# A change to a kernel

A Trainium2 kernel in raw Bass. Each change is traced through the code before it is run; then its result is given, and at the end why.

## The inputs

From the reference program:

~~~python
kernel_name = 'mk_prb_d4_jaxref_r8_78a222'
~~~

The reference program's inputs, by name, type and shape:

~~~text
L0_attn_x: float32 [2, 1024, 128]
L0_attn_Wq: float32 [128, 128]
L0_attn_bq: float32 [128]
L0_attn_Wdown: float32 [128, 32]
L0_attn_bdown: float32 [32]
L0_attn_Wup: float32 [32, 256]
L0_attn_bup: float32 [256]
L0_attn_Wout: float32 [128, 128]
L0_attn_bout: float32 [128]
L0_ffn_Ws: float32 [128, 8]
L0_ffn_bs: float32 [8]
L0_ffn_Wg: float32 [8, 128, 344]
L0_ffn_Wu: float32 [8, 128, 344]
L0_ffn_Wd: float32 [8, 344, 128]
L1_attn_W_in: float32 [128, 512]
L1_attn_conv_k: float32 [4, 128, 256]
L1_attn_conv_b: float32 [256]
L1_attn_W_x: float32 [256, 96]
L1_attn_W_dt: float32 [64, 256]
L1_attn_b_dt: float32 [256]
L1_attn_A_log: float32 [256, 16]
L1_attn_D: float32 [256]
L1_attn_W_out: float32 [256, 128]
L1_ffn_Wg: float32 [128, 16]
L1_ffn_w1: float32 [16, 128, 512]
L1_ffn_w2: float32 [16, 512, 128]
L2_attn_W_qkv: float32 [128, 384]
L2_attn_b_qkv: float32 [384]
L2_attn_W_proj: float32 [128, 128]
L2_attn_b_proj: float32 [128]
L2_ffn_gate_w: float32 [32, 128]
L2_ffn_w1: float32 [32, 128, 96]
L2_ffn_w3: float32 [32, 128, 96]
L2_ffn_w2: float32 [32, 96, 128]
L2_ffn_e_bias: float32 [32]
L3_attn_w_q: float32 [128, 1024]
L3_attn_w_k: float32 [128, 1024]
L3_attn_w_v: float32 [128, 1024]
L3_attn_w_o: float32 [1024, 128]
L3_ffn_hasher_w: float32 [32, 128]
L3_ffn_keys: float32 [32, 32]
L3_ffn_values_down: float32 [32, 128, 32]
L3_ffn_values_up: float32 [32, 32, 128]
L3_ffn_scale: float32 [1]
~~~

## The kernel

This version passes the check below. Parts that the changes do not touch are left out, as marked.

~~~python
from contextlib import ExitStack
import numpy as np
import concourse.bass as bass
from concourse import mybir
F32 = mybir.dt.float32
BF16 = mybir.dt.bfloat16
U32 = mybir.dt.uint32
ALU = mybir.AluOpType
ACT = mybir.ActivationFunctionType
AX = mybir.AxisListType
P = 128
D = 128
B = 2
T = 1024
NT = B * T
TILES = NT // P
CH = 512
NCH = NT // CH
# ... lines 19 to 22 left out
    def __init__(self, sem, base=0):
        self.sem, self.base, self.n = sem, base, 0
# ... lines 25 to 39 left out
    s.sb = lambda name, shape, dt=F32: s.ctx.enter_context(nc.sbuf_tensor(name + tag, shape, dt))
    def sem(name):
        handle = s.ctx.enter_context(nc.semaphore(name + tag))
        if g is not None:
            g.used.append(handle)
        return handle
    s.sem = sem
# ... lines 47 to 58 left out
def setup(nc, g, A):
    s = open_scope(nc, g)
    with s.ctx:
        loaded = s.sem("setup_loaded")
        copied = s.sem("setup_copied")
        block = s.ctx.enter_context(nc.Block())
        @block.sync
        def _(sp):
            sp.dma_start(g.x[:], A["x"].rearrange("(i p) d -> p i d", p=P)).then_inc(loaded, 16)
            sp.dma_start(g.ident[:], A["ident"]).then_inc(loaded, 16)
            sp.wait_ge(loaded, 32)
        @block.vector
        def _(dve):
            dve.wait_ge(loaded, 32)
            nc.vector.tensor_copy(g.identb[:], g.ident[:]).then_inc(copied, 1)
            dve.wait_ge(copied, 1)
def residual_norm(nc, g, first, last):
    s = open_scope(nc, g)
    ps = g.ps
    with s.ctx:
# ... lines 79 to 139 left out
        def _(act):
# ... lines 141 to 144 left out
            for q in range(1, 4, 2):
                act.wait_ge(xturned, q + 1)
                nc.scalar.copy(g.xnT[:, q * CH:(q + 1) * CH], ps[:, 4 + q, :]).then_inc(xcopied, 1)
# ... lines 148 to 158 left out
def head_mixing(nc, g, s, W):
    QB, KB = 6, 7
    ps = g.ps
# ... lines 162 to 205 left out
    outc = s.sem("hm_out_copied")
# ... lines 207 to 213 left out
    def scalar(act, i, step, late):
        if (step, late) in ((0, False), (1, False)):
            e = step
            act.wait_ge(projd, i * 2 + e)
            nc.scalar.copy(xs[:, e, :], g.xnT[:, bass.ds((i * 2 + e) * P, P)]).then_inc(staged, 1)
# ... lines 219 to 222 left out
        if (step, late) in ((4, True), (6, True)):
# ... lines 224 to 227 left out
            nc.scalar.activation(prob[:, e], less[:, e], ACT.Exp, scale=scale).then_inc(expd, 1)
        if (step, late) in ((9, False), (10, False)):
            e = step - 9
            act.wait_ge(turned, i * 2 + e + 1)
            nc.scalar.copy(oT[:, e, :], ps[:, KB, 0:P]).then_inc(tcopied, 1)
        if (step, late) in ((9, True), (10, True)):
            e = step - 9
            act.wait_ge(outd, i * 2 + e + 1)
            nc.scalar.activation(g.branchT[:, bass.ds((i * 2 + e) * P, P)], ps[:, QB, 384:512], ACT.Identity,
                                 bias=bout[:]).then_inc(outc, 1)
    def tensor(pe, i, step, late):
        if (step, late) in ((0, False), (1, True)):
# ... lines 240 to 242 left out
            if e == 0:
                pe.wait_ge(outc, i * 2)
# ... lines 245 to 251 left out
        if (step, late) in ((9, False), (10, False)):
            e = step - 9
            pe.wait_ge(normd, i * 2 + e + 1)
            nc.tensor.transpose(ps[:, KB, 0:P], norm[:, e, :], g.ident[:]).then_inc(turned, 1)
        if (step, late) in ((9, True), (10, True)):
            e = step - 9
            pe.wait_ge(tcopied, i * 2 + e + 1)
            pe.wait_ge(outc, i * 2 + e)
# ... lines 260 to 269 left out
    def gpsimd(pool):
        pool.wait_ge(loaded, ALL)
        with pool.Fori(0, TILES // 2) as i:
            for e in range(2):
# ... lines 274 to 290 left out
                pool.sem_inc(multp, 1)
# ... lines 292 to 300 left out
    def vector(dve, i, step, late):
# ... lines 302 to 320 left out
        for e in range(2):
# ... lines 322 to 334 left out
            if (step, late) == (8 + 2 * e, False):
                dve.wait_ge(vec, n + 3)
                dve.wait_ge(turned, i * 2)
                nc.vector.tensor_tensor(norm[:, e, :].rearrange("p (h d) -> p h d", d=HD), mixed[:, e],
                                        inv[:, e, :, None].to_broadcast([P, HEADS, HD]), ALU.mult).then_inc(normd, 1)
# ... lines 340 to 347 left out
def stage_heads(sp, nc, qk, Q, K, n, landed):
    b, h0 = n // 4, (n % 4) * 4
    for dst, which, terms in ((Q, 0, SPLIT_Q), (K, 1, SPLIT_K)):
        src = qk[which].rearrange("s (h j) n -> s j h n", j=HD)
        for t, part in enumerate(terms):
            sp.dma_start(dst[HD * t:HD * (t + 1), :, :],
                         src[part][:, bass.ds(h0, 4), bass.ds(b * T, T)]).then_inc(landed, 16)
def project_qkv(nc, g, qk, Vp, Q, K, landed, W, qscale):
    s = open_scope(nc, g)
    ps = g.ps
    with s.ctx:
# ... lines 359 to 378 left out
        def _(sp):
# ... lines 380 to 388 left out
            for j in range(2):
                sp.wait_ge(stored[j], 16 * NCH)
# ... lines 391 to 411 left out
        def _(act):
            with act.Fori(0, NCH) as c:
                for j in range(2):
                    act.wait_ge(wholed, c * 2 + (j + 1))
                    act.wait_ge(stored[j], c * 16)
                    nc.scalar.copy(parts[:, j, 0, :], whole[:, j, :]).then_inc(hi_done, 1)
                for j in range(2):
                    act.wait_ge(rest_done, c * 2 + (j + 1))
                    nc.scalar.copy(parts[:, j, 1, :], rest[:, j, :]).then_inc(mid_done, 1)
        @block.vector
        def _(dve):
# ... lines 423 to 427 left out
            with dve.Fori(0, NCH) as c:
                for j in range(2):
                    dve.wait_ge(product, c * 2 + (j + 1))
                    dve.wait_ge(lo_done, c * 2)
                    nc.vector.tensor_scalar(whole[:, j, :], ps[:, j, :], bias[:, j:j + 1], qscale if j == 0 else 1.0,
                                            ALU.add, ALU.mult).then_inc(wholed, 1)
# ... lines 434 to 439 left out
def column_softmax_attention(nc, g, qk, Vp, Q, K, landed, W, outT):
    s = open_scope(nc, g)
    ps = g.ps
    AV = 6
    UN = KT * QUAD
    RING = 3
    PR = 8
    with s.ctx:
# ... lines 448 to 479 left out
        def _(pool):
            pool.sem_inc(vd, VDL)
# ... lines 482 to 486 left out
            def divide(n, e):
                for jt in range(KT):
# ... lines 489 to 491 left out
                    nc.gpsimd.tensor_tensor(vdiv[:, jt % 2, :, 0:HD], V[e][:, jt],
                                            inv[:, jt % 2, :, None].to_broadcast([P, QUAD, HD]), ALU.mult).then_inc(vd, 1)
# ... lines 494 to 504 left out
        def _(pe):
            def scores(n, e, rnd, u):
# ... lines 507 to 511 left out
                bank = 2 * (u % RING)
# ... lines 513 to 544 left out
            pe.sem_inc(av, AVL)
# ... lines 546 to 555 left out
        def _(act):
            def exp(n, u):
# ... lines 558 to 561 left out
                bank = 2 * (u % RING)
# ... lines 563 to 565 left out
            def step(n, more):
# ... lines 567 to 572 left out
                nc.scalar.copy(dst, ps[:, AV:AV + 2, :].rearrange("p b n -> p (b n)")).then_inc(oc, 1)
            act.sem_inc(ex, EXL)
# ... lines 575 to 581 left out
        def _(dve):
# ... lines 583 to 589 left out
            def largest(n, u):
# ... lines 591 to 594 left out
                bank = 2 * (u % RING)
# ... lines 596 to 613 left out
def route(nc, g, W, combT, experts, top, kind, prefetch, meanwhile=None):
    s = open_scope(nc, g)
    ps = g.ps
    E = experts
    with s.ctx:
# ... lines 619 to 645 left out
        copied = s.sem("rt_copied")
# ... lines 647 to 663 left out
        def _(pe):
            pe.wait_ge(loaded, ALL)
            if kind == "keys":
                for c in range(NCH):
                    nc.tensor.matmul(ps[0:32, 1 + c, :], wh[:], g.xnT[:, c * CH:(c + 1) * CH], start=True, stop=True).then_inc(hashed, 1)
                pe.wait_ge(hcopied, NCH)
# ... lines 670 to 682 left out
        def _(act):
            if kind == "keys":
                for c in range(NCH):
                    act.wait_ge(hashed, c + 1)
                    nc.scalar.copy(hT[:, c * CH:(c + 1) * CH], ps[0:32, 1 + c, :]).then_inc(hcopied, 1)
# ... lines 688 to 690 left out
            else:
                act.wait_ge(ve, 2 + TILES)
                nc.scalar.activation(val[:], rest[:], ACT.Exp).then_inc(activ, 1)
# ... lines 694 to 696 left out
            for c in range(NCH):
                act.wait_ge(turned, c + 1)
                nc.scalar.copy(combT[0:3 * E, c * CH:(c + 1) * CH], ps[0:3 * E, 4 + c, :]).then_inc(copied, 1)
            act.wait_ge(copied, NCH)
        @block.vector
        def _(dve):
            done = Count(ve)
            wide = lambda t, k: t[:, :, k:k + 1].to_broadcast([P, TILES, E])
# ... lines 705 to 743 left out
            if kind == "keys":
                done.inc(nc.vector.tensor_scalar(inv[:], inv[:], scale[:, 0:1], None, ALU.mult))
                done.wait(dve)
            done.inc(nc.vector.tensor_tensor(val[:], pick[:], inv[:, :, None].to_broadcast([P, TILES, E]), ALU.mult))
# ... lines 748 to 755 left out
def gated_experts(nc, g, W, experts, hidden, top, kind, gated=True, add=False, add_xn=False, beside=None, meanwhile=None):
# ... lines 757 to 759 left out
    ps = g.ps
    GB, UB, CB, OB = 0, 2, 4, 5
    with s.ctx:
        combT = s.sb("combT", [P, NT], BF16)
        wg = s.sb("wg", [P, FT, P])
        wu = s.sb("wu", [P, FT, P]) if gated else None
# ... lines 766 to 770 left out
        todo = [("wg", wg), ("wd", wd), ("sel", sel)] + ([("wu", wu)] if gated else [])
# ... lines 772 to 776 left out
        route(nc, g, W, combT, experts, top, kind, load_weights, meanwhile)
# ... lines 778 to 786 left out
        summed = s.sem("ge_out_summed")
# ... lines 788 to 803 left out
        def _(pe):
            if side:
                pe.wait_ge(side.loaded, side.all_loaded)
            with pe.Fori(0, NCH) as c:
                where = bass.ds(c * CH, CH)
# ... lines 809 to 814 left out
                for f in range(FT):
# ... lines 816 to 822 left out
                    if gated:
                        nc.tensor.matmul(ps[:, UB + f % 2, :], wu[:, f, :], g.xnT[:, where], start=True, stop=True)
                    pe.wait_ge(hidd, n + f)
                    nc.tensor.matmul(ps[:, CB, :], sel[:, f, :], combT[:, where], start=True, stop=True).then_inc(up, 1)
# ... lines 827 to 832 left out
        def _(act):
            if side:
                act.wait_ge(side.loaded, side.all_loaded)
            with act.Fori(0, NCH) as c:
                n = c * FT
                for f in range(FT):
# ... lines 839 to 841 left out
                    act.wait_ge(gud if gated else hidd, n + (f - 1) if f >= 2 else n)
# ... lines 843 to 846 left out
        def _(dve):
            if side:
                dve.wait_ge(side.loaded, side.all_loaded)
            with dve.Fori(0, NCH) as c:
                n = c * FT
                where = bass.ds(c * CH, CH)
                for f in range(FT):
# ... lines 854 to 859 left out
                    if gated:
                        nc.vector.tensor_tensor(gu[:, f % 2, :], act_g[:, f % 2, :], ps[:, UB + f % 2, :], ALU.mult).then_inc(gud, 1)
                        dve.wait_ge(gud, n + (f + 1))
                    nc.vector.tensor_tensor(hid[:, f % 2, :], (gu if gated else act_g)[:, f % 2, :], ps[:, CB, :],
                                            ALU.mult).then_inc(hidd, 1)
# ... lines 865 to 869 left out
                if add or side:
                    nc.vector.tensor_tensor(g.branchT[:, where], g.branchT[:, where], ps[:, OB, :], ALU.add).then_inc(stored, 1)
                else:
                    nc.vector.tensor_copy(g.branchT[:, where], ps[:, OB, :]).then_inc(stored, 1)
                if add_xn:
                    dve.wait_ge(stored, c + 1)
                    nc.vector.tensor_tensor(g.branchT[:, where], g.branchT[:, where], g.xnT[:, where], ALU.add).then_inc(summed, 1)
            dve.wait_ge(stored, NCH)
            if add_xn:
                dve.wait_ge(summed, NCH)
DI, NS, DTR, TAPS = 256, 16, 64, 4
G = DI // P
PADT = T + TAPS - 1
DT_MIN, DT_MAX = 0.001, 0.1
# ... lines 884 to 890 stand in the diff
    with s.ctx:
        win, convk, convb, wxdt, wxbc, wdt, bdt = (t.weights[n] for n in ("win", "convk", "convb", "wxdt", "wxbc", "wdt", "bdt"))
        xs = s.sb("xs", [P, G, B * PADT])
        dtraw = s.sb("dtraw", [DTR, 2, CH])
        rest = s.sb("rest", [96, 2, CH])
        mid = s.sb("mid", [96, 2, CH], BF16)
        loaded, ALL = t.loaded, 16 * len(t.weights)
        cleared = s.sem("si_cleared")
        xsd, xsc = s.sem("si_xs"), s.sem("si_xs_copied")
        resd, resc = s.sem("si_res"), s.sem("si_res_silu")
        cvd, cvc = s.sem("si_conv"), s.sem("si_u")
# ... lines 902 to 907 stand in the diff
        @block.sync
        def _(sp):
# ... lines 910 to 915 stand in the diff
        @block.tensor
        def _(pe):
            pe.wait_ge(loaded, ALL)
            pe.wait_ge(cleared, 1)
            with pe.Fori(0, NCH) as c:
                here = bass.ds(c * CH, CH)
                pe.wait_ge(xsc, c)
                for k in range(G):
                    mm = nc.tensor.matmul(ps[:, XS + k, :], win[:, k, :], g.xnT[:, here], start=True, stop=True)
                mm.then_inc(xsd, 1)
                pe.wait_ge(dpc, c)
                for k in range(G):
                    mm = nc.tensor.matmul(ps[:, RES + k, :], win[:, G + k, :], g.xnT[:, here], start=True, stop=True)
                mm.then_inc(resd, 1)
                pe.wait_ge(xsc, c + 1)
                pe.wait_ge(cvc, c)
                for k in range(G):
                    for tap in range(TAPS):
                        mm = nc.tensor.matmul(ps[:, CV + k, :], convk[:, k, tap, :], xs[:, k, at(c, tap)],
                                              start=(tap == 0), stop=(tap == TAPS - 1))
# ... lines 936 to 941 stand in the diff
                for k in range(G):
                    mm = nc.tensor.matmul(ps[0:96, BCB, :], wxbc[:, k, :], t.uT[:, k, here], start=(k == 0), stop=(k == G - 1))
                mm.then_inc(prd, 1)
                pe.wait_ge(dtc, c + 1)
                pe.wait_ge(resc, c + 1)
                for k in range(G):
                    mm = nc.tensor.matmul(ps[:, RES + k, :], wdt[:, k, :], dtraw[:, 0, :], start=True, stop=True)
                mm.then_inc(dpd, 1)
# ... lines 950 to 957 stand in the diff
                nc.scalar.activation(t.uT[:, 0, here], ps[:, CV, :], ACT.Silu, bias=convb[:, 0:1])
                nc.scalar.activation(t.uT[:, 1, here], ps[:, CV + 1, :], ACT.Silu, bias=convb[:, 1:2]).then_inc(cvc, 1)
# ... lines 960 to 965 stand in the diff
            nc.gpsimd.memset(xs[:], 0.0).then_inc(cleared, 1)
            pool.wait_ge(table_cleared, 16 * ES)
            for i in range(TILES):
                nc.gpsimd.indirect_dma_start(dispatch, bass.IndirectOffsetOnAxis(ap=r.scatter[:, i:i + 1], axis=0),
                                             g.xn[:, i, :], None).then_inc(sent, 16)
            pool.wait_ge(sent, 16 * TILES)
        @block.vector
        def _(dve):
            dve.wait_ge(loaded, ALL)
            with dve.Fori(0, NCH) as c:
                here = bass.ds(c * CH, CH)
# ... lines 977 to 980 left out
                nc.vector.tensor_copy(t.bc[:, here], ps[0:96, BCB, :]).then_inc(bcs, 1)
                dve.wait_ge(bcs, n + 1)
                nc.vector.tensor_tensor(rest[:, 0, :], ps[0:96, BCB, :], t.bc[:, here], ALU.subtract).then_inc(bcs, 1)
                dve.wait_ge(bcs, n + 2)
                nc.vector.tensor_copy(mid[:, 0, :], rest[:, 0, :]).then_inc(bcs, 1)
                dve.wait_ge(bcs, n + 3)
                nc.vector.tensor_copy(t.bc[32:64, here], mid[32:64, 0, :]).then_inc(bcs, 1)
                nc.vector.tensor_tensor(t.bc[64:96, here], rest[64:96, 0, :], mid[64:96, 0, :], ALU.subtract).then_inc(bcs, 1)
                dve.wait_ge(dpd, c + 1)
# ... lines 990 to 1003 stand in the diff
        zero = s.sb("zero", [P, CH], BF16)
        skip = read[:, 0]
        gated = t.du
# ... lines 1007 to 1014 stand in the diff
        readd = s.sem("ss_read")
        summed = s.sem("ss_summed")
        ycopied = s.sem("ss_y_copied")
        gatedd = s.sem("ss_gated")
        outd = s.sem("ss_out")
        outc = s.sem("ss_out_copied")
        back = s.sb("back", [P, TILES, D])
        got, addd = s.sem("ss_got"), s.sem("ss_added")
        block = s.ctx.enter_context(nc.Block())
# ... lines 1024 to 1029 stand in the diff
            pe.sem_inc(summed, 1)
            pe.wait_ge(zeroed, 1)
# ... lines 1032 to 1068 stand in the diff
        def _(act):
            for b in range(B):
                with act.Fori(0, NS // 2) as i:
# ... lines 1072 to 1102 stand in the diff
                                                 bass.IndirectOffsetOnAxis(ap=r.gather[:, i:i + 1], axis=0)).then_inc(got, 16)
        @block.vector
        def _(dve):
            dve.sem_inc(scand, G)
            dve.sem_inc(readd, G)
            nc.vector.memset(zero[:], 0.0).then_inc(zeroed, 1)
            for b in range(B):
                with dve.Fori(0, NS // 2) as i:
# ... lines 1111 to 1126 stand in the diff
                    nc.vector.scalar_tensor_tensor(skip[:, k, :], t.uT[:, k, here], t.Dskip[:, k:k + 1],
                                                   ps[:, Y + 2 * k:Y + 2 * k + 2, :].rearrange("p b n -> p (b n)"),
                                                   ALU.mult, ALU.add).then_inc(ycopied, 1)
                dve.wait_ge(ycopied, (b + 1) * G)
                for k in range(G):
                    nc.vector.tensor_tensor(gated[:, k, here], skip[:, k, :], t.sres[:, k, here], ALU.mult).then_inc(gatedd, 1)
            dve.wait_ge(gatedd, B * G)
            dve.wait_ge(got, 16 * TILES)
            for i in range(TILES):
# ... lines 1136 to 1142 stand in the diff
        t.weights = {n: s.sb(n, list(W[n].shape), BF16 if n == "seln" else F32)
                     for n in ("win", "convk", "convb", "wxdt", "wxbc", "wdt", "bdt", "alog", "seln", "D")}
        t.alog, t.seln, t.Dskip = t.weights["alog"], t.weights["seln"], t.weights["D"]
        t.loaded = s.sem("si_loaded")
        def load_weights(sp):
            for n, d in t.weights.items():
                sp.dma_start(d[:], W[n]).then_inc(t.loaded, 16)
        r.factor = s.sb("factor", [P, TILES])
        r.gather = s.sb("gather", [P, TILES], U32)
        r.scatter = s.sb("scatter", [P, TILES], U32)
        switch_route(nc, g, W, r, load_weights)
        t.sres = s.sb("sres", [P, G, NT])
        t.uT = s.sb("uT", [P, G, NT])
        t.delta = s.sb("delta", [P, G, NT])
# ... lines 1157 to 1165 stand in the diff
    with s.ctx:
        wr = s.sb("wr", [P, ES])
        iota = s.sb("iota", [P, ES])
        tri = s.sb("tri", [P, P], BF16)
        ones = s.sb("ones", [P, P], BF16)
# ... lines 1171 to 1213 left out
        def _(act):
            act.wait_ge(expd, 1)
            nc.scalar.activation(ex[:], less[:], ACT.Exp).then_inc(expd, 1)
            act.wait_ge(expd, 2)
        @block.vector
        def _(dve):
# ... lines 1220 to 1223 left out
            wide = lambda a: a[:, :, None].to_broadcast([P, TILES, ES])
# ... lines 1225 to 1235 left out
            then(nc.vector.tensor_tensor(hot[:], iota[:, None, :].to_broadcast([P, TILES, ES]), wide(idxf), ALU.is_equal))
# ... lines 1237 to 1242 left out
            then(nc.vector.tensor_tensor_scan(upto[:].rearrange("p e i -> p (e i)"), restart[:].rearrange("p e i -> p (e i)"),
                                              tot[:].rearrange("p e i -> p (e i)"), 0.0, ALU.mult, ALU.add))
# ... lines 1245 to 1247 left out
            then(nc.vector.tensor_tensor(place[:], place[:], hot[:], ALU.mult))
            then(nc.vector.tensor_reduce(loc[:], place[:], AX.X, ALU.add))
            then(nc.vector.tensor_scalar(valid[:], loc[:], CAP + 0.5, None, ALU.is_lt))
            then(nc.vector.tensor_tensor(r.factor[:], total[:], valid[:], ALU.mult))
            then(nc.vector.tensor_scalar(loc[:], loc[:], float(CAP), -1.0, ALU.min, ALU.add))
            then(nc.vector.scalar_tensor_tensor(row[:, 0], idxf[:], float(CAP), loc[:], ALU.mult, ALU.add))
            then(nc.vector.tensor_tensor(row[:, 1], row[:, 0], token[:], ALU.subtract))
            then(nc.vector.tensor_tensor(row[:, 2], row[:, 1], valid[:], ALU.mult))
# ... lines 1256 to 1258 left out
def switch_experts(nc, g, W, t, dispatch, expert_out):
    s = open_scope(nc, g)
    ps = g.ps
    HB, OB, TB = 0, 2, 4
    with s.ctx:
# ... lines 1264 to 1280 left out
        def _(sp):
            sp.dma_start(rows[:], dispatch[0:DUMP, :].rearrange("(e p) d -> p e d", p=P)).then_inc(rowsl, 16)
# ... lines 1283 to 1285 left out
            def store(n, e):
                sp.wait_ge(oc, n + 1)
                sp.dma_start(expert_out[bass.ds(n * CAP, CAP), :], eo[:, e % 2, :]).then_inc(os_[e % 2], 16)
            with sp.Fori(0, ES // SLOTS - 1) as i:
                for e in range(SLOTS):
                    sp.wait_ge(od, i * SLOTS + (e + 1))
                    nxt = bass.ds(i * SLOTS + (e + SLOTS), 1)
# ... lines 1293 to 1328 left out
        def _(act):
            nc.scalar.activation(t.delta[:], t.delta[:], ACT.Exp).then_inc(expd, 1)
            nc.scalar.activation(t.A[:], t.alog[:], ACT.Exp).then_inc(expd, 1)
            act.wait_ge(expd, 2)
            nc.scalar.activation(t.delta[:], t.delta[:], ACT.Ln, bias=1.0).then_inc(lnd, 1)
# ... lines 1334 to 1339 left out
        def _(dve):
# ... lines 1341 to 1344 left out
            nc.vector.tensor_scalar(t.delta[:], t.delta[:], DT_MIN, DT_MAX, ALU.max, ALU.min).then_inc(clipd, 1)
            nc.vector.tensor_scalar(t.A[:], t.A[:], -1.0, None, ALU.mult).then_inc(clipd, 1)
            dve.wait_ge(clipd, 2)
            nc.vector.tensor_tensor(t.du[:], t.delta[:], t.uT[:], ALU.mult).then_inc(dud, 1)
# ... lines 1349 to 1360 left out
HALF = KT // 2
# ... lines 1362 to 1366 left out
def dilated_attention(nc, g, W, outT):
    s = open_scope(nc, g)
    ps = g.ps
    PB, TB, OB = 2, 4, 6
    WIDE = 3 * P
    UN = 2 * KT
    with s.ctx:
# ... lines 1374 to 1393 left out
        copied = s.sem("da_copied")
# ... lines 1395 to 1417 left out
        def _(sp):
            sp.dma_start(w[:], W["wqkv"][0]).then_inc(wloaded, 16)
            sp.dma_start(mask[:], W["mask"]).then_inc(const, 16)
            with sp.Fori(0, PAIRS - 1) as hp:
                sp.wait_ge(projected, hp * 2 * NPROJ + 2 * NPROJ)
                sp.dma_start(w[:], W["wqkv"][bass.ds(hp + 1, 1)].rearrange("a p s n -> (a p) s n")).then_inc(wloaded, 16)
# ... lines 1424 to 1426 left out
        def _(pe):
            def project(n, b, j, bank):
                which, c = PROJ[j]
                if j == 0:
                    pe.wait_ge(wloaded, (n // B) * 16 + 16)
# ... lines 1432 to 1442 left out
            def scores(n, b, qt, h):
                u = 2 * qt + h
                if qt == 0:
                    pe.wait_ge(copied, n * NPROJ + NPROJ)
# ... lines 1447 to 1454 left out
            def turn(n, b, qt, h):
# ... lines 1456 to 1459 left out
                for k in range(width(qt) // P):
                    bank, at = (TB, 0) if k == 0 else (TB + 1, k - 1)
                    mm = nc.tensor.transpose(ps[:, bank, at * P:(at + 1) * P], probs[qt % 2][h][:, k * P:(k + 1) * P], g.ident[:])
                mm.then_inc(tr, 1)
            def weigh(n, b, qt):
                pe.wait_ge(ev_dve, n * UN + (2 * qt + 2))
                pe.wait_ge(ev_act, n * UN + (2 * qt + 2))
                half = qt // HALF
# ... lines 1468 to 1482 left out
            def slot(n, b, i, more):
# ... lines 1484 to 1490 left out
                if more:
                    for j in IN_SLOT[i]:
                        pe.wait_ge(copied, (n + 1) * NPROJ + max(j - 1, 0))
# ... lines 1494 to 1512 left out
        def _(act):
            def copy_projected(n, b, j, bank):
# ... lines 1515 to 1517 left out
                if which == "q":
# ... lines 1519 to 1521 left out
                    nc.scalar.activation(Q[b][1][rows, c * CH:(c + 1) * CH], ps[rows, bank, :], ACT.Copy,
                                         scale=HEAD3 ** -0.5).then_inc(copied, 1)
                elif which == "v":
                    nc.scalar.copy(V[b][:, 4 * c:4 * c + 4, :], ps[:, bank, :].rearrange("p (k d) -> p k d", d=P)).then_inc(copied, 1)
# ... lines 1526 to 1532 left out
            def copy_turned(n, b, qt, h):
# ... lines 1534 to 1537 left out
                nc.scalar.copy(farT[h][:, c0:c1, :, qt, :], src).then_inc(ev_act, 1)
            def copy_out(n, b, half):
                act.wait_ge(av, n * KT + 4 * (half + 1))
                dst = outT[:, bass.ds(n // B, 1), b * T + half * CH:b * T + (half + 1) * CH].rearrange("p a n -> p (a n)")
                nc.scalar.copy(dst, ps[:, OB + half, :]).then_inc(oc, 1)
# ... lines 1543 to 1557 left out
            act.wait_ge(cleared, 2 * B + 2)
# ... lines 1559 to 1563 left out
            with act.Fori(0, PAIRS - 1) as hp:
                for i in range(2, B * KT + 2):
                    slot(hp * B + i // KT, i // KT % B, i % KT, True)
            for i in range(2, B * KT):
                slot((PAIRS - 1) * B + i // KT, i // KT, i % KT, i < KT)
            end = B * PAIRS - 1
# ... lines 1570 to 1572 left out
            act.wait_ge(oc, 2 * B * PAIRS)
        @block.gpsimd
        def _(pool):
            for b in range(B):
# ... lines 1577 to 1581 left out
        def _(dve):
            def copy_projected(n, b, j, bank):
                which, c = PROJ[j]
                dve.wait_ge(projected, n * NPROJ + (j + 1))
                dve.wait_ge(copied, n * NPROJ + j)
                if which == "k":
                    nc.vector.tensor_copy(K[b][:, c * CH:(c + 1) * CH], ps[:, bank, :]).then_inc(copied, 1)
                else:
                    nc.vector.tensor_copy(VR[b][:, c], ps[:, bank, :].rearrange("p (r d) -> p r d", d=P)).then_inc(copied, 1)
            def largest(n, b, qt, h):
# ... lines 1592 to 1596 left out
                nc.vector.tensor_scalar(negmax[:, u:u + 1], mx[:, u:u + 1], -1.0, None, ALU.mult).then_inc(mxd, 1)
# ... lines 1598 to 1602 left out
            def divide(n, b, qt, h):
# ... lines 1604 to 1607 left out
                nc.vector.tensor_scalar(p[:, 0:m], p[:, 0:m], inv[:, u:u + 1], None, ALU.mult).then_inc(divd, 1)
# ... lines 1609 to 1639 left out
            with dve.Fori(0, PAIRS - 1) as hp:
                for i in range(2, B * KT + 2):
                    slot(hp * B + i // KT, i // KT % B, i % KT, True)
            for i in range(2, B * KT):
                slot((PAIRS - 1) * B + i // KT, i // KT, i % KT, i < KT)
            end = B * PAIRS - 1
# ... lines 1646 to 1649 left out
def output_projection(nc, g, s, W, outT, terms, by_residue=False):
    OPB, OPN = 1, 3
    ps = g.ps
    wo = s.sb("op_weights", [P, terms, P])
# ... lines 1654 to 1658 left out
    def sync(sp):
        sp.dma_start(wo[:], W["wout"]).then_inc(loaded, 16)
        if bo:
            sp.dma_start(bo[:], W["bout"]).then_inc(loaded, 16)
    def tensor(pe):
        pe.wait_ge(loaded, ALL)
        for c in range(NCH):
            if c >= OPN:
                pe.wait_ge(stored, c - OPN + 1)
            for q in range(terms):
                mm = nc.tensor.matmul(ps[:, OPB + c % OPN, :], wo[:, q, :], outT[:, q, c * CH:(c + 1) * CH],
                                      start=(q == 0), stop=(q == terms - 1))
            mm.then_inc(product, 1)
    def scalar(act):
        act.wait_ge(loaded, ALL)
        for c in range(NCH):
            act.wait_ge(product, c + 1)
            dst, src = g.branchT[:, c * CH:(c + 1) * CH], ps[:, OPB + c % OPN, :]
# ... lines 1677 to 1681 left out
            else:
                nc.scalar.copy(dst, src).then_inc(stored, 1)
        act.wait_ge(stored, NCH)
# ... lines 1685 to 1687 left out
def program(nc, A, out, scratch, layers=(0, 1, 2, 3)):
    g = open_scope(nc)
    with g.ctx:
        g.x = g.sb("x", [P, TILES, D])
        g.xn = g.sb("xn", [P, TILES, D])
        g.xnT = g.sb("xnT", [P, NT])
        g.branchT = g.sb("branchT", [P, NT])
        g.ident = g.sb("ident", [P, P])
        g.identb = g.sb("identb", [P, P], BF16)
        g.ps = g.ctx.enter_context(nc.psum_tensor("ps", [P, 8, CH], F32))
        setup(nc, g, A)
        for n, layer in enumerate(layers):
            if n == 2:
                clear_semaphores(nc, g.used)
            residual_norm(nc, g, first=(n == 0), last=False)
            LAYERS[layer](nc, g, A, scratch)
        residual_norm(nc, g, first=False, last=True)
        finish(nc, g, out)
def weights(A, layer):
    return {k[3:]: v for k, v in A.items() if k.startswith(f"L{layer}_")}
def layer0(nc, g, A, scratch):
# ... lines 1709 to 1715 stand in the diff
    with s.ctx:
        outT = s.sb("outT", [P, HEADS // QUAD, NT])
        ss = open_scope(nc, g)
        with ss.ctx:
            Vp = ss.sb("Vp", [P, TILES, P])
# ... lines 1721 to 1723 left out
            project_qkv(nc, g, scratch["qk"], Vp, Q, K, landed, W, float(HD) ** -0.5)
            column_softmax_attention(nc, g, scratch["qk"], Vp, Q, K, landed, W, outT)
        projection = output_projection(nc, g, s, W, outT, HEADS // QUAD)
        gated_experts(nc, g, W, experts=32, hidden=96, top=4, kind="sigmoid", add=True, meanwhile=projection)
def layer3(nc, g, A, scratch):
    W = weights(A, 3)
    s = open_scope(nc, g)
    with s.ctx:
        outT = s.sb("outT3", [P, PAIRS, NT])
        dilated_attention(nc, g, W, outT)
        projection = output_projection(nc, g, s, W, outT, PAIRS, by_residue=True)
        gated_experts(nc, g, W, experts=32, hidden=32, top=4, kind="keys", gated=False, add=True, add_xn=True,
                      meanwhile=projection)
LAYERS = {0: layer0, 1: layer1, 2: layer2, 3: layer3}
def _layouts(i):
    f, bf = np.float32, np.dtype("bfloat16")
    A = {"x": i["L0_attn_x"].reshape(NT, D), "ident": np.eye(P, dtype=f)}
# ... lines 1741 to 1759 left out
    half = lambda v: v.reshape(G, P).T
    wx = i["L1_attn_W_x"].reshape(G, P, DTR + 2 * NS).transpose(1, 0, 2)
    A["L1_win"] = i["L1_attn_W_in"].reshape(D, 4, P)
    A["L1_convk"] = i["L1_attn_conv_k"].reshape(TAPS, P, G, P).transpose(1, 2, 0, 3)
    A["L1_convb"] = half(i["L1_attn_conv_b"])
# ... lines 1765 to 1767 left out
    A["L1_bdt"] = half(i["L1_attn_b_dt"])
    A["L1_alog"] = i["L1_attn_A_log"].reshape(G, P, NS).transpose(1, 0, 2)
    A["L1_D"] = half(i["L1_attn_D"])
    A["L1_wo"] = i["L1_attn_W_out"].reshape(G, P, D).transpose(1, 0, 2)
    A["L1_seln"] = np.broadcast_to(np.concatenate([np.eye(2 * NS)] * 3)[:, :, None], (96, 2 * NS, P)).astype(bf)
# ... lines 1773 to 1776 left out
    A["L1_token"] = (DUMP + np.arange(NT)).reshape(TILES, P).T.astype(f)
# ... lines 1778 to 1827 left out
    A["L3_wkeys"] = i["L3_ffn_keys"].T
    A["L3_scale"] = np.broadcast_to(i["L3_ffn_scale"], (P, 1))
    return {k: np.ascontiguousarray(v) for k, v in A.items()}
def _make(nc, A, out_shape, **options):
    aps = {k: nc.dram_tensor("in_" + k, v.shape, mybir.dt.from_np(v.dtype), kind="ExternalInput").ap() for k, v in A.items()}
# ... lines 1833 to 1838 stand in the diff
    import concourse.bacc as bacc
    from concourse.bass_utils import run_bass_kernel_spmd
    nc = bacc.Bacc("TRN2", target_bir_lowering=False, num_devices=1)
    A = _layouts({k: np.asarray(v) for k, v in inputs.items()})
    _make(nc, A, (NT, D))
    r = run_bass_kernel_spmd(nc, [{"in_" + k: v for k, v in A.items()}], core_ids=[0])
    return r.results[0]["out_x"].reshape(B, T, D)
~~~

## The check

Each version is built for the chip and then run in the instruction-level simulator with its race detector on. The run must end, and the outputs must be finite and agree with the reference within bounds. A version can fail by a data race, a semaphore race, a deadlock, NaN or inf, wrong values, a read of memory that it has not written, or a refusal by the build. The simulator fills memory that was never written with NaN and refuses most reads of bytes that still belong to an earlier tile. The race detector takes semaphore waits and drains, with what follows from them, as order. Queue order serves between TensorE's matmuls and transposes, except in the row-tile case below; on another engine it does not order a compute instruction's write after an earlier compute instruction's read, whatever the distance. It also counts as data races, when nothing orders them, two engines on one PSUM bank and 32-partition quadrant, reads included; two matmuls from different row tiles of one tiling mode into one bank and quadrant; and two Pool instructions in which different Q7 cores both read or both write the same 16 partitions, the cores being counted from each operand's start partition. A wait on an engine's compute instruction covers its earlier compute instructions. Most reads of SBUF or PSUM bytes last written under another tensor's name are refused, padding included.

## Change 1, to the kernel above

~~~diff
--- before.py
+++ after.py
@@ -884,7 +884,7 @@
 ES, CAP, FH = 16, P, 512
 FS = FH // P
 DUMP = ES * CAP
-def scan_inputs(nc, g, W, t, r, dispatch):
+def scan_inputs(nc, g, W, t, r, dispatch, b_rows):
     s = open_scope(nc, g)
     ps = g.ps
     XS, RES, CV, DTB, BCB = 0, 2, 4, 6, 7
@@ -902,6 +902,8 @@
         prd, dtc = s.sem("si_dt_bc"), s.sem("si_dt_copied")
         bcs = s.sem("si_bc_split")
         dpd, dpc = s.sem("si_dt_projected"), s.sem("si_dt_clamped")
+        brow = s.sb("b_row", [NS, 2, CH])
+        bcopied, bstored = s.sem("si_b_copied"), [s.sem(f"si_b_stored{e}") for e in range(2)]
         zero_rows = s.sb("zero_rows", [P, D])
         zeroed, table_cleared, sent = s.sem("si_zeroed"), s.sem("si_table_cleared"), s.sem("si_sent")
         block = s.ctx.enter_context(nc.Block())
@@ -910,6 +912,11 @@
             sp.wait_ge(zeroed, 1)
             for e in range(ES):
                 sp.dma_start(dispatch[e * CAP:(e + 1) * CAP, :], zero_rows[:]).then_inc(table_cleared, 16)
+            for c in range(NCH):
+                sp.wait_ge(bcopied, c + 1)
+                sp.dma_start(b_rows[:, c * CH:(c + 1) * CH], brow[:, c % 2, :]).then_inc(bstored[c % 2], 16)
+            for e in range(2):
+                sp.wait_ge(bstored[e], 16 * NCH // 2)
             sp.wait_ge(loaded, ALL)
         def at(c, tap=TAPS - 1):
             return bass.ds(c * CH + (c // 2) * (TAPS - 1) + tap, CH)
@@ -936,6 +943,7 @@
                 mm.then_inc(cvd, 1)
                 pe.wait_ge(cvc, c + 1)
                 pe.wait_ge(dtc, c)
+                pe.wait_ge(bcopied, c)
                 pe.wait_ge(bcs, c * 5)
                 for k in range(G):
                     nc.tensor.matmul(ps[0:DTR, DTB, :], wxdt[:, k, :], t.uT[:, k, here], start=(k == 0), stop=(k == G - 1))
@@ -950,8 +958,8 @@
         @block.scalar
         def _(act):
             act.wait_ge(loaded, ALL)
-            with act.Fori(0, NCH) as c:
-                here = bass.ds(c * CH, CH)
+            for c in range(NCH):
+                here = slice(c * CH, (c + 1) * CH)
                 act.wait_ge(resd, c + 1)
                 nc.scalar.activation(t.sres[:, :, here], ps[:, RES:RES + G, :], ACT.Silu).then_inc(resc, 1)
                 act.wait_ge(cvd, c + 1)
@@ -960,6 +968,9 @@
                 act.wait_ge(prd, c + 1)
                 act.wait_ge(dpd, c)
                 nc.scalar.copy(dtraw[:, 0, :], ps[0:DTR, DTB, :]).then_inc(dtc, 1)
+                if c >= 2:
+                    act.wait_ge(bstored[c % 2], 16 * (c // 2))
+                nc.scalar.copy(brow[:, c % 2, :], ps[0:NS, BCB, :]).then_inc(bcopied, 1)
         @block.gpsimd
         def _(pool):
             nc.gpsimd.memset(zero_rows[:], 0.0).then_inc(zeroed, 1)
@@ -990,14 +1001,14 @@
                 nc.vector.tensor_scalar(t.delta[:, 0, here], ps[:, RES, :], bdt[:, 0:1], 0.0, ALU.add, ALU.min)
                 nc.vector.tensor_scalar(t.delta[:, 1, here], ps[:, RES + 1, :], bdt[:, 1:2], 0.0, ALU.add, ALU.min).then_inc(dpc, 1)
             dve.wait_ge(dpc, NCH)
-def state_scan(nc, g, W, t, r, expert_out):
+def state_scan(nc, g, W, t, r, b_rows, expert_out):
     s = open_scope(nc, g)
     ps = g.ps
-    BB, CB, Y = 0, 2, 4
+    CB, DB, Y = 0, 2, 4
+    RING = 4
+    wide = lambda bank: ps[:, bank:bank + 2, :].rearrange("p b n -> p (b n)")
     with s.ctx:
-        bsp = s.sb("b_spread", [P, 2, T])
-        csp = s.sb("c_spread", [P, 2, T])
-        decay = s.sb("decay", [P, 2, G, T])
+        bsp = s.sb("b_spread", [P, RING, T])
         drive = s.sb("drive", [P, 2, G, T])
         state = s.sb("state", [P, G, T])
         read = s.sb("read", [P, 2, G, T])
@@ -1007,8 +1018,8 @@
         wo = s.sb("wo", [P, G, P])
         loaded = s.sem("ss_loaded")
         zeroed = s.sem("ss_zeroed")
-        spread = s.sem("ss_spread")
-        copied = s.sem("ss_spread_copied")
+        bloaded = [s.sem(f"ss_b_loaded{e}") for e in range(RING)]
+        spread = s.sem("ss_c_spread")
         decayd = s.sem("ss_decay")
         drived = s.sem("ss_drive")
         scand = s.sem("ss_scan")
@@ -1024,6 +1035,13 @@
         @block.sync
         def _(sp):
             sp.dma_start(wo[:], W["wo"]).then_inc(loaded, 16)
+            for n in range(B * NS):
+                b, m = n // NS, n % NS
+                if n >= RING:
+                    sp.wait_ge(drived, (n - RING) * G + G)
+                sp.dma_start(bsp[:, n % RING, :], b_rows[m, b * T:(b + 1) * T].partition_broadcast(P)).then_inc(bloaded[n % RING], 16)
+            for e in range(RING):
+                sp.wait_ge(bloaded[e], 16 * B * NS // RING)
             sp.wait_ge(loaded, 16)
         @block.tensor
         def _(pe):
@@ -1032,37 +1050,39 @@
             pe.wait_ge(loaded, 16)
             def spread_state(b, m):
                 n = m + b * NS
-                pe.wait_ge(copied, n * 2)
-                for j, bank in ((0, BB), (1, CB)):
-                    for half in range(2):
-                        mm = nc.tensor.matmul(ps[:, bank + half, :], t.seln[:, bass.ds(m + j * NS, 1), :].rearrange("k a p -> k (a p)"),
-                                              t.bc[:, b * T + half * CH:b * T + (half + 1) * CH], start=True, stop=True)
-                    mm.then_inc(spread, 1)
-            def sum_state(m, e):
-                for k in range(G):
-                    pe.wait_ge(readd, m * G + (G + k + 1))
-                    for half in range(2):
-                        mm = nc.tensor.matmul(ps[:, Y + 2 * k + half, :], g.ident[:], read[:, e, k, half * CH:(half + 1) * CH],
-                                              start=False, stop=False, skip_group_check=True)
-                mm.then_inc(summed, 1)
+                pe.wait_ge(readd, n * G + G)
+                for half in range(2):
+                    mm = nc.tensor.matmul(ps[:, CB + half, :], t.seln[:, bass.ds(m + NS, 1), :].rearrange("k a p -> k (a p)"),
+                                          t.bc[:, b * T + half * CH:b * T + (half + 1) * CH], start=True, stop=True)
+                mm.then_inc(spread, 1)
+            def sum_state(m, e, k):
+                pe.wait_ge(readd, m * G + (G + k + 1))
+                for half in range(2):
+                    mm = nc.tensor.matmul(ps[:, Y + 2 * k + half, :], g.ident[:], read[:, e, k, half * CH:(half + 1) * CH],
+                                          start=False, stop=False, skip_group_check=True)
+                if k == G - 1:
+                    mm.then_inc(summed, 1)
             for b in range(B):
                 pe.wait_ge(ycopied, b * G)
                 for k in range(2 * G):
                     nc.tensor.matmul(ps[:, Y + k, :], zero[:, 0:P], zero[:], start=True, stop=False, skip_group_check=True)
                 spread_state(b, 0)
-                spread_state(b, 1)
                 with pe.Fori(0, NS // 2 - 1) as i:
                     for e in range(2):
-                        spread_state(b, i * 2 + (e + 2))
-                        sum_state(i * 2 + (b * NS + e), e)
-                sum_state(b * NS + NS - 2, 0)
-                sum_state(b * NS + NS - 1, 1)
+                        sum_state(i * 2 + (b * NS + e), e, 0)
+                        spread_state(b, i * 2 + (e + 1))
+                        sum_state(i * 2 + (b * NS + e), e, 1)
+                sum_state(b * NS + NS - 2, 0, 0)
+                spread_state(b, NS - 1)
+                sum_state(b * NS + NS - 2, 0, 1)
+                for k in range(G):
+                    sum_state(b * NS + NS - 1, 1, k)
             for c in range(NCH):
                 pe.wait_ge(gatedd, (c // 2 + 1) * G)
                 if c >= 2:
                     pe.wait_ge(outc, c - 1)
                 for k in range(G):
-                    mm = nc.tensor.matmul(ps[:, BB + c % 2, :], wo[:, k, :], gated[:, k, c * CH:(c + 1) * CH],
+                    mm = nc.tensor.matmul(ps[:, CB + c % 2, :], wo[:, k, :], gated[:, k, c * CH:(c + 1) * CH],
                                           start=(k == 0), stop=(k == G - 1))
                 mm.then_inc(outd, 1)
         @block.scalar
@@ -1072,31 +1092,24 @@
                     for e in range(2):
                         m = i * 2 + e
                         n = i * 2 + (b * NS + e)
-                        act.wait_ge(spread, n * 2 + 1)
-                        act.wait_ge(drived, n * G)
-                        nc.scalar.copy(bsp[:, e, :], ps[:, BB:BB + 2, :].rearrange("p b n -> p (b n)")).then_inc(copied, 1)
-                        act.wait_ge(spread, n * 2 + 2)
-                        act.wait_ge(readd, n * G)
-                        nc.scalar.copy(csp[:, e, :], ps[:, CB:CB + 2, :].rearrange("p b n -> p (b n)")).then_inc(copied, 1)
-                        act.wait_ge(scand, n * G)
                         for k in range(G):
-                            nc.scalar.activation(decay[:, e, k, :], t.delta[:, k, b * T:(b + 1) * T], ACT.Exp,
+                            act.wait_ge(scand, n * G + (G + k))
+                            nc.scalar.activation(wide(DB), t.delta[:, k, b * T:(b + 1) * T], ACT.Exp,
                                                  scale=t.A[:, k, bass.ds(m, 1)]).then_inc(decayd, 1)
             for c in range(NCH):
                 act.wait_ge(outd, c + 1)
-                nc.scalar.copy(g.branchT[:, c * CH:(c + 1) * CH], ps[:, BB + c % 2, :]).then_inc(outc, 1)
+                nc.scalar.copy(g.branchT[:, c * CH:(c + 1) * CH], ps[:, CB + c % 2, :]).then_inc(outc, 1)
             act.wait_ge(outc, NCH)
         @block.gpsimd
         def _(pool):
-            pool.sem_inc(drived, G)
             for b in range(B):
-                with pool.Fori(0, NS // 2) as i:
-                    for e in range(2):
-                        n = i * 2 + (b * NS + e)
-                        pool.wait_ge(copied, n * 2 + 1)
-                        pool.wait_ge(scand, n * G)
+                with pool.Fori(0, NS // RING) as i:
+                    for e in range(RING):
+                        n = i * RING + (b * NS + e)
+                        pool.wait_ge(bloaded[e], i * 16 + (b * NS // RING + 1) * 16)
                         for k in range(G):
-                            nc.gpsimd.tensor_tensor(drive[:, e, k, :], t.du[:, k, b * T:(b + 1) * T], bsp[:, e, :],
+                            pool.wait_ge(scand, n * G + k)
+                            nc.gpsimd.tensor_tensor(drive[:, e % 2, k, :], t.du[:, k, b * T:(b + 1) * T], bsp[:, e, :],
                                                     ALU.mult).then_inc(drived, 1)
                 for i in range(b * TILES // B, (b + 1) * TILES // B):
                     nc.gpsimd.indirect_dma_start(back[:, i, :], None, expert_out,
@@ -1111,16 +1124,15 @@
                     for e in range(2):
                         n = i * 2 + (b * NS + e)
                         dve.wait_ge(summed, n)
-                        dve.wait_ge(readd, n * G + G)
                         for k in range(G):
                             dve.wait_ge(decayd, n * G + (k + 1))
-                            dve.wait_ge(drived, n * G + (G + k + 1))
-                            nc.vector.tensor_tensor_scan(state[:, k, :], decay[:, e, k, :], drive[:, e, k, :], 0.0,
+                            dve.wait_ge(drived, n * G + (k + 1))
+                            dve.wait_ge(readd, n * G + (k + 1))
+                            nc.vector.tensor_tensor_scan(state[:, k, :], wide(DB), drive[:, e, k, :], 0.0,
                                                          ALU.mult, ALU.add).then_inc(scand, 1)
-                        for k in range(G):
                             dve.wait_ge(scand, n * G + (G + k + 1))
-                            dve.wait_ge(copied, n * 2 + 2)
-                            nc.vector.tensor_tensor(read[:, e, k, :], state[:, k, :], csp[:, e, :], ALU.mult).then_inc(readd, 1)
+                            dve.wait_ge(spread, n + 1)
+                            nc.vector.tensor_tensor(read[:, e, k, :], state[:, k, :], wide(CB), ALU.mult).then_inc(readd, 1)
                 dve.wait_ge(summed, (b + 1) * NS + 1)
                 here = slice(b * T, (b + 1) * T)
                 for k in range(G):
@@ -1136,7 +1148,7 @@
                 nc.vector.scalar_tensor_tensor(g.x[:, i, :], back[:, i, :], r.factor[:, i:i + 1], g.x[:, i, :],
                                                ALU.mult, ALU.add).then_inc(addd, 1)
             dve.wait_ge(addd, TILES)
-def scan_and_experts(nc, g, W, dispatch, expert_out):
+def scan_and_experts(nc, g, W, dispatch, expert_out, b_rows):
     s = open_scope(nc, g)
     t, r = Tensors(), Tensors()
     with s.ctx:
@@ -1157,9 +1169,9 @@
         t.du = s.sb("du", [P, G, NT])
         t.A = s.sb("A", [P, G, NS])
         t.bc = s.sb("bc", [96, NT], BF16)
-        scan_inputs(nc, g, W, t, r, dispatch)
+        scan_inputs(nc, g, W, t, r, dispatch, b_rows)
         switch_experts(nc, g, W, t, dispatch, expert_out)
-        state_scan(nc, g, W, t, r, expert_out)
+        state_scan(nc, g, W, t, r, b_rows, expert_out)
 def switch_route(nc, g, W, r, prefetch):
     s = open_scope(nc, g)
     ps = g.ps
@@ -1709,7 +1721,7 @@
     W = weights(A, 0)
     gated_experts(nc, g, W, experts=8, hidden=344, top=2, kind="softmax", beside=head_mixing)
 def layer1(nc, g, A, scratch):
-    scan_and_experts(nc, g, weights(A, 1), scratch["dispatch"], scratch["expert_out"])
+    scan_and_experts(nc, g, weights(A, 1), scratch["dispatch"], scratch["expert_out"], scratch["b_rows"])
 def layer2(nc, g, A, scratch):
     W = weights(A, 2)
     s = open_scope(nc, g)
@@ -1833,6 +1845,7 @@
     out = nc.dram_tensor("out_x", out_shape, F32, kind="ExternalOutput").ap()
     scratch = {"qk": nc.dram_tensor("qk_parts", (2, 3, P, NT), BF16, kind="Internal").ap(),
                "dispatch": nc.dram_tensor("dispatch", (DUMP + NT, D), F32, kind="Internal").ap(),
+               "b_rows": nc.dram_tensor("b_rows", (NS, NT), F32, kind="Internal").ap(),
                "expert_out": nc.dram_tensor("expert_out", (DUMP, D), F32, kind="Internal").ap()}
     program(nc, aps, out, scratch, **options)
 def kernel(**inputs):
~~~

### Trace

1. The hunks, in order.
- `scan_inputs` gains the parameter `b_rows`, new SBUF `brow` [16, 2, 512] fp32, and semaphores `bcopied` and `bstored[0..1]`.
- Its sync block stores `brow[:, c % 2, :]` to DRAM `b_rows` for four chunks.
- Its tensor block adds `pe.wait_ge(bcopied, c)` before the DTB/BCB matmuls.
- Its scalar loop is unrolled and gains a copy of `ps[0:NS, BCB, :]` (bank 7) into `brow`.
- `state_scan`: PSUM becomes CB = 0-1, DB = 2-3, Y = 4-7; `bsp` becomes a ring of four filled by DMA; `csp` and `decay` leave SBUF; `copied` goes, `bloaded[0..3]` comes.
- PE spreads only C, and the sums are split by k. ACT writes exp into DB. Pool drops its `drived` seed. DVE scans from DB and multiplies by CB directly.
- Callers pass `b_rows`, and `_make` declares it as (16, 2048) fp32.

2. The `brow` store path. NCH = 4. ACT writes slot 0 at c = 0, slot 1 at c = 1, slot 0 at c = 2 after `bstored[0] >= 16`, and slot 1 at c = 3 after `bstored[1] >= 16`. SP waits `bcopied >= c + 1` before each DMA. Each slot has two stores, so 32 in all, and `16 * NCH // 2` = 32. Each `bstored` has one DMA in flight at a time. The DRAM slice [16, 512] matches `brow[:, s, :]`. The closing waits mean the data has landed before the block ends. The slots hold.

3. PE against the new reader of bank 7. At chunk c, PE waits `bcopied >= c` and `bcs >= c * 5` before it rewrites DTB and BCB. So chunk 1's matmul follows ACT's `brow` copy of chunk 0 as well as DVE's split of chunk 0. The write-after-read side is ordered for both readers.

4. What holds the two readers of bank 7 apart from each other? ACT runs `act.wait_ge(prd, c + 1)`, `act.wait_ge(dpd, c)`, the copy of `ps[0:DTR, DTB, :]`, and then, for c >= 2, a wait on `bstored`. Then it runs `nc.scalar.copy(brow[:, c % 2, :], ps[0:NS, BCB, :])`. DVE runs `nc.vector.tensor_copy(t.bc[:, here], ps[0:96, BCB, :])` and later the subtract, which reads `ps[0:96, BCB, :]` again. Both engines touch bank 7 in quadrant 0: ACT on partitions 0-15, DVE on 0-95.

5. The ACT-after-DVE direction at c = 0. ACT's waits there are `resd >= 1`, `cvd >= 1`, `prd >= 1` and `dpd >= 0`, and the `bstored` wait is absent. The matmul that raises `prd` to 1 is the one that makes chunk 0's BCB product, so it says nothing about DVE having read it. None of these counts depends on `bcs` reaching 1 or 2 for chunk 0. At c = 2, `dpd >= 2` and `bstored[0] >= 16` are events of earlier chunks. So ACT never waits for DVE's reads of the same chunk.

6. The DVE-after-ACT direction. Lines 977 to 980, just before the DVE copy, are left out, but the diff does not alter them, and `bcopied` is a new name, so they cannot wait on it. A wait there on an older ACT semaphore such as `dtc` at c + 1 would cover only ACT work up to the `dtraw` copy, which stands before the `brow` copy. A wait on a later ACT event, `resc` at c + 2, would have to pass PE's `pe.wait_ge(dpc, c + 1)`, which DVE raises only at the end of the same trip; that would hang, so it cannot be there. The pair is unordered in both directions, in all four chunks.

7. Does read against read count? The Trainium skill's PSUM page states that two engines on one bank and quadrant at once raise PSUM_COLLISION, ScalarE read with VectorE read included, and that colliding readers mostly get wrong data. The check also names reads. This is a fault on every schedule, since no semaphore edge joins the pair.

8. The scan's DB bank. `scand` is seeded with 2. ACT's write (n, k) waits 2n + 2 + k, which is every earlier scan: for (0, 0) it is 2, met by the seed; for (0, 1) it is 3, after scan (0, 0); for (31, 1) it is 65. DVE's scan waits `decayd >= 2n + k + 1`. Writer and reader of banks 2-3 alternate strictly.

9. The CB banks. `readd` is seeded with 2. `spread_state` for n waits 2n + 2, so both reads of n - 1 are over. DVE waits `spread >= n + 1`. PE issues spread 0, then for m = 0..13 sum k0, spread m + 1, sum k1, then sum 14 k0, spread 15, sum 14 k1, and both sums of 15. Spread m + 1 needs `readd` 2m + 4, and the reads of m need only spread m and scan m, so nothing waits in a circle. The later `outd` matmuls in banks 0-1 follow the last `readd` waits.

10. The SBUF rings. Pool's drive (n, k) waits `scand >= 2n + k`, which means 2n + k - 2 scans are done; the one needed, (n - 2, k), is scan number 2n + k - 3 in order. That suffices. Loads wait `drived >= 2(n - 4) + 2`, right without the seed, and Pool waits `bloaded[e] >= 16(i + 4b + 1)`. For b = 1, i = 3 that is 128, and eight loads per slot give 128. DVE's `drived >= 2n + k + 1` also matches the unseeded count.

11. `read` and `state`. A scan into `state[:, k]` waits `readd >= 2n + k + 1`, hence read (n - 1, k). `read[:, e]` waits `summed >= n`, seeded with 1, hence the sums through n - 2. At b = 1, `skip` aliases `read[:, 0]`; DVE's wait on scan (16, 0), issued after the gating product, covers that earlier reader.

12. Operands. The scan has one PSUM tensor and one SBUF tensor, and so does the product. Pool touches only SBUF. ACT writes fp32 to PSUM. `b_rows` is fully written before `state_scan` reads it. SBUF falls in `state_scan` and grows 4 KiB in `scan_inputs`, whose total cannot be formed from the printed lines.

13. Weighing: the rewritten scan holds up. The new ACT copy out of BCB meets DVE's bank 7 reads with no order, first in chunk 0, before `state_scan` begins. The forecast is a data race of the PSUM bank kind.

Verdict before the run: it fails with a data race (chance of passing: 4 in 100).

### Result

The version failed with a data race.

~~~text
PsumBankConflict: PSUM bank conflict (core 0): Activation READ(ps) and the earlier DVE READ(ps) both use PSUM bank 7, partitions 0-31, and nothing orders them: the earlier instruction is DVE instruction #567 and engine Activation is only synchronized with DVE instructions through #566.
Prior Instruction I-1984 : DVE TensorCopy out=[dt.bfloat16@bc_6_set:R[DVE_tmp_1987][[2048, 96], [1, 512]]] in=[dt.float32@ps_set+3584:[[4096, 96], [1, 512]]]  update:S[si_bc_split_8]++1
Current Instruction I-1873 : ACT TensorCopy out=[dt.float32@b_row_8_set:[[1024, 16], [1, 512]]] in=[dt.float32@ps_set+3584:[[4096, 16], [1, 512]]]  update:S[si_b_copied_8]++1
~~~

## Trying a fix

Steps 4 to 6 found this: the ACT read into `b_row_8_set` and DVE's `TensorCopy` into `bc_6_set` (I-1984, #567) share PSUM bank 7, with ACT synchronized only through #566. ACT must wait for chunk c's second `bcs` increment, which also covers the subtract's read.

~~~diff
--- before.py
+++ after.py
@@ -971,4 +971,5 @@
                 if c >= 2:
                     act.wait_ge(bstored[c % 2], 16 * (c // 2))
+                act.wait_ge(bcs, c * 5 + 2)
                 nc.scalar.copy(brow[:, c % 2, :], ps[0:NS, BCB, :]).then_inc(bcopied, 1)
         @block.gpsimd
~~~

DVE raises `bcs` five times a chunk, and its two bank 7 reads are the first two, so `c * 5 + 2` places both before ACT's read. PE already holds the next rewrite behind `bcopied` and all five counts. DVE needs nothing from ACT after the `dtraw` copy to reach them, so no circle is likely. What remains is a fault in `state_scan` that the early stop hid; its recounted semaphores looked sound. Chance of passing: 86 in 100.

The patched version stopped with an error in the simulator.

~~~text
RuntimeError: Attempt to update semaphore #181 ge_out_copied_21 but it's being used by a software dma
~~~

### A second try, on top of the first

The first fault is gone: the race message no longer appears, and a fault that it hid shows. Semaphore #181 is `ge_out_copied_21`, an engine's semaphore in a late scope, yet the simulator holds that number as a software DMA's. The printed software DMAs are Pool's two `indirect_dma_start` loops, which raise `sent` and `got`. Both names come from `s.sem`, so their numbers return at scope exit, and clearing likely resets the value, not the binding. Change 1 allocates three more semaphores in `scan_inputs`, all before `sent`, and a net three more in `state_scan` before `got`. That likely moved one onto a number that layer 3 hands out again. A repair can keep both numbers from any engine. Taking them from the program's own scope does so whatever the allocation order.

~~~diff
--- before.py
+++ after.py
@@ -906,5 +906,5 @@
         bcopied, bstored = s.sem("si_b_copied"), [s.sem(f"si_b_stored{e}") for e in range(2)]
         zero_rows = s.sb("zero_rows", [P, D])
-        zeroed, table_cleared, sent = s.sem("si_zeroed"), s.sem("si_table_cleared"), s.sem("si_sent")
+        zeroed, table_cleared, sent = s.sem("si_zeroed"), s.sem("si_table_cleared"), g.sent
         block = s.ctx.enter_context(nc.Block())
         @block.sync
@@ -1032,5 +1032,5 @@
         outc = s.sem("ss_out_copied")
         back = s.sb("back", [P, TILES, D])
-        got, addd = s.sem("ss_got"), s.sem("ss_added")
+        got, addd = g.got, s.sem("ss_added")
         block = s.ctx.enter_context(nc.Block())
         @block.sync
@@ -1709,4 +1709,5 @@
         g.identb = g.sb("identb", [P, P], BF16)
         g.ps = g.ctx.enter_context(nc.psum_tensor("ps", [P, 8, CH], F32))
+        g.sent, g.got = g.sem("si_sent"), g.sem("ss_got")
         setup(nc, g, A)
         for n, layer in enumerate(layers):
~~~

`g` lives until the program ends, so neither number can reach `ge_out_copied_21` or another engine's name. Each is used in one layer only and counts from zero, so leaving them out of `g.used` costs nothing. The risks are a third software DMA in left-out lines, and two numbers fewer for later scopes, which could bring a semaphore back uncleared if the pool is tight. Both look less likely than a pass. Chance of passing: 77 in 100.

The patched version passed the check.

The run passes with both hunks in place, though not on a chip. The `bcs` wait cures the bank race by placing ACT's read of each chunk after DVE's two. Holding `sent` and `got` in `g` cures the refused update and leaves two numbers fewer for other scopes. Which of the two had #181, and what clearing leaves bound, stay guesses at left-out lines; neither move ran alone.

## Why change 1 failed

The rule that decides the first fault, in the check and on the Trainium skill's PSUM page, is that two engines on one bank and 32-partition quadrant need an order, reads included. Before the change ACT had no copy out of BCB, so only DVE read it. The second `bcs` rise of a chunk is the subtract's, DVE's last read of the bank.

The second fault follows another rule, borne out by the simulator's refusal: a semaphore number in use by a software DMA may not be updated as an ordinary semaphore. Before the change the numbers fell so that the check passed, which nothing in the printed lines guaranteed.

A chip would be harmed if the bank 7 reads overlap: the page reports PSUM_COLLISION and mostly wrong data for ScalarE read against VectorE read (not run for this kernel). What a chip does with the second fault was not run.

The trace in hindsight. Steps 4 to 6 decided the first fault and hold: same bank and quadrant, and no ACT wait that depends on DVE's `bcs` of the same chunk.

Recounted: `bloaded` 16(3 + 4 + 1) = 128 with eight loads per slot; scan (n - 2, k) is number 2n + k - 3; `readd` 2m + 4 for spread m + 1. All agree.

Step 6 reasoned around left-out lines just before the DVE copy; it excluded an order there by the new name `bcopied` and by the `dpc` chain, and the first result settles that.

The trace counted the values of the new semaphores but not their numbers. Change 1 adds three in `scan_inputs` and a net three in `state_scan`, and the refusal in a later layer came to light only once the race was mended. The patched version keeps the rewritten scan, which settles steps 8 to 11 for the checker.

To carry over. When a change gives a PSUM bank and 32-partition quadrant a second reading engine, look for an order between the two reads, by waits or drains, direct or through other engines. Waits on the producing matmul, and the writer's waits on both readers, do not by themselves order the reads of one chunk. When it also adds semaphores, ask whether a number that a software DMA uses can be handed to an engine later.
